# Two transformer layers with adjacency-masked multi-head attention and a feed-forward block

A Trainium2 kernel in raw Bass, and a series of changes to it. Each change is traced through the code, then its result is given.

Each of the two layers runs three phases, `project`, `attend` and `feed_forward`, and all five engines meet in `phase_barrier` between them. In `attend` PE interleaves two streams: jobs, nearly all of which score a query tile into the three banks of `ps_a` so that DVE can take the row maximum with `take_max`, and steps, which recompute the scores with the negated maximum and the mask in `ps_b` for the exponential on ACT and the product with `v_sb`. Pool turns adjacency tiles into `mask_n` and `mask_t` in the order of `mask_order`, and SP loads those tiles and `q_t` and stores the outputs. Counting semaphores order the engines: `a_scored` and `a_done` between PE and DVE, `b_scored`, `b_exped` and `pv_done` between PE and ACT, and `n_made` and `t_made` from Pool.

## The inputs

The reference program's inputs, by name, type and shape:

~~~text
x: float32 [4096, 128]
adj: int32 [4096, 4096]
L0_gnn_w_qkv: float32 [128, 384]
L0_gnn_w_proj: float32 [128, 128]
L0_gnn_b_proj: float32 [128]
L0_gnn_w1: float32 [128, 512]
L0_gnn_b1: float32 [512]
L0_gnn_w2: float32 [512, 128]
L0_gnn_b2: float32 [128]
L0_gnn_g1: float32 [128]
L0_gnn_be1: float32 [128]
L0_gnn_g2: float32 [128]
L0_gnn_be2: float32 [128]
L1_gnn_w_qkv: float32 [128, 384]
L1_gnn_w_proj: float32 [128, 128]
L1_gnn_b_proj: float32 [128]
L1_gnn_w1: float32 [128, 512]
L1_gnn_b1: float32 [512]
L1_gnn_w2: float32 [512, 128]
L1_gnn_b2: float32 [128]
L1_gnn_g1: float32 [128]
L1_gnn_be1: float32 [128]
L1_gnn_g2: float32 [128]
L1_gnn_be2: float32 [128]
~~~

## The kernel

This version passes the check below.

~~~python
from contextlib import ExitStack
import concourse.bass as bass
from concourse import mybir
ALU = mybir.AluOpType
ACT = mybir.ActivationFunctionType
AXIS = mybir.AxisListType
F32 = mybir.dt.float32
F32R = mybir.dt.float32r
BF16 = mybir.dt.bfloat16
I32 = mybir.dt.int32
U32 = mybir.dt.uint32
P = 128
N = 4096
HEADS, HD = 8, 16
PAIRS = HEADS // 2
FF = 512
LAYERS = 2
EPS = 1e-5
SCALE = HD ** -0.5
MASKED = -(2.0 ** 100)
LOWEST = -3e38
TILE = 512
NB = N // TILE
NS = TILE // P
MT = N // P
CHUNK = 1024
NC = N // CHUNK
KROWS = 3 * HD
BROWS = KROWS + 2
VW = HD + 1
A_BANKS = 3
P_SLOTS = 3
Q_SLOTS = 3
T_SLOTS = 4
LEAD = 16
JOBS, JOB_AT = [], {}
for _nb in range(NB):
    for _u in range(NS * 8 * HEADS):
        if _nb > 0 and _u == 4:
            for _p in range(PAIRS):
                JOB_AT["turn", _nb - 1, _p] = len(JOBS)
                JOBS.append(("turn", _nb - 1, _p, 0, 0))
        _q, _mb, _h = _u // (8 * HEADS), _u // HEADS % 8, _u % HEADS
        JOB_AT["score", _nb, _q, _mb, _h] = len(JOBS)
        JOBS.append(("score", _nb, _q, _mb, _h))
for _p in range(PAIRS):
    JOB_AT["turn", NB - 1, _p] = len(JOBS)
    JOBS.append(("turn", NB - 1, _p, 0, 0))
NJ = len(JOBS)
FIRST_JOBS = NS * 8 * HEADS + PAIRS + LEAD
STEPS = NB * 2 * MT
def jobs_before(t):
    nb, r = t // (2 * MT), t % (2 * MT)
    return min(FIRST_JOBS + nb * (NS * 8 * HEADS + PAIRS) + 4 * r + min(r, PAIRS), NJ)
def step_of_job(j):
    return (j - FIRST_JOBS) * 2 * MT / (NS * 8 * HEADS + PAIRS)
def chunk_jobs(nb, q, c):
    return JOB_AT["score", nb, q, 2 * c, 0], JOB_AT["score", nb, q, 2 * c + 1, HEADS - 1]
C_QK, C_V, C_PROJ, C_W1, C_W2 = 0, 1024, 1152, 1280, 1792
C_BP, C_B2, C_G1, C_BE1, C_G2, C_BE2, C_B1 = 2304, 2432, 2560, 2561, 2562, 2563, 2564
WCOLS = 2568
S_Q, S_K, S_ONES = 0, 1, 2
def gnn_kernel(nc, x, adj, adj_t, weights, signs, ident, ident_f, out):
    ctx = ExitStack()
    with ctx:
        def sb(name, shape, dt):
            return ctx.enter_context(nc.sbuf_tensor(name, shape, dt))
        def sem(name):
            return ctx.enter_context(nc.semaphore(name))
        q_dram = nc.dram_tensor("q_dram", (NB, P, PAIRS, TILE), F32, kind="Internal").ap()
        o_dram = nc.dram_tensor("attn_dram", (NB, P, 2, TILE), F32, kind="Internal").ap()
        idb = sb("idb", [P, P], BF16)
        idf = sb("idf", [P, P], F32)
        sgn = sb("sgn", [P, 4], F32)
        minus_half = sb("minus_half", [P, NS], F32)
        wts = sb("wts", [P, WCOLS], F32)
        k_t = sb("k_t", [P, PAIRS, N], F32R)
        q_t = sb("q_t", [P, Q_SLOTS, PAIRS, TILE], F32R)
        v_sb = sb("v_sb", [P, MT, HEADS * VW + 16], F32)
        adj_in = sb("adj_in", [P, 2, CHUNK], I32)
        adjt_in = sb("adjt_in", [P, T_SLOTS, TILE], I32)
        mask_n = sb("mask_n", [P, 2, CHUNK], BF16)
        spill = sb("spill", [P, A_BANKS, TILE], BF16)
        pmax = sb("pmax", [P, 2, NS * HEADS, 8], F32)
        neg = sb("neg", [P, NS * HEADS], F32)
        neg_hi = sb("neg_hi", [P, NS * HEADS], F32)
        stage = sb("stage", [P, NS * PAIRS, P], F32)
        o_sb = sb("o_sb", [P, 2, TILE], F32)
        arena = sb("arena", [P, P_SLOTS * 4 * TILE + MT * TILE // 2], F32)
        p_buf = arena[:, 0:P_SLOTS * 4 * TILE].rearrange("p (s j c) -> p s j c", s=P_SLOTS, j=4)
        mask_t = arena[:, P_SLOTS * 4 * TILE:].bitcast(BF16).rearrange("p (s c) -> p s c", s=MT)
        at = [0]
        def carve(cols):
            a = arena[:, at[0]:at[0] + cols]
            at[0] += cols
            return a
        xt = carve(2 * NS * P).rearrange("p (s t c) -> p s t c", s=2, t=NS)
        xn = carve(2 * NS * P).rearrange("p (s t c) -> p s t c", s=2, t=NS)
        xn_t = carve(2 * TILE).rearrange("p (s c) -> p s c", s=2)
        stats = carve(NS * 6).rearrange("p (t c) -> p t c", t=NS)
        mv = carve(2 * NS * 2).rearrange("p (s t c) -> p s t c", s=2, t=NS)
        ve = carve(NS)
        rstd = carve(2 * NS).rearrange("p (s t) -> p s t", s=2)
        shared = at[0]
        t1 = carve(4 * TILE).rearrange("p (s c) -> p s c", s=4)
        q_out = carve(2 * PAIRS * TILE).rearrange("p (s i c) -> p s i c", s=2, i=PAIRS)
        at[0] = shared
        o_in = carve(2 * TILE).rearrange("p (a c) -> p a c", a=2)
        rsum = carve(NS * HEADS)
        attn = carve(NS * P)
        attn_t = carve(TILE)
        x2 = carve(NS * P)
        x2_b = carve(NS * P)
        x3 = carve(NS * P)
        g_t = carve(4 * TILE).rearrange("p (f c) -> p f c", f=4)
        PS = ctx.enter_context(nc.psum_tensor("PS", [P, 8, TILE], F32))
        ps_b, ps_o, ps_a = PS[:, 0:4, :], PS[:, 4, :], PS[:, 5:8, :]
        loaded, w_here, x_copied, set_up, phase_end = (
            sem("loaded"), sem("w_here"), sem("x_copied"), sem("set_up"), sem("phase_end"))
        x_loaded = [sem("x_loaded_0"), sem("x_loaded_1")]
        var_ready, rstd_ready = sem("var_ready"), sem("rstd_ready")
        xn_ready, xn_turned, xn_kept = sem("xn_ready"), sem("xn_turned"), sem("xn_kept")
        qk_ready, t1_ready, qk_kept, v_ready, v_kept = (
            sem("qk_ready"), sem("t1_ready"), sem("qk_kept"), sem("v_ready"), sem("v_kept"))
        q_stored = [sem("q_stored_0"), sem("q_stored_1")]
        q_loaded = [sem(f"q_loaded_{i}") for i in range(Q_SLOTS)]
        adj_loaded, adjt_loaded = [sem("adj_loaded_0"), sem("adj_loaded_1")], [
            sem(f"adjt_loaded_{i}") for i in range(T_SLOTS)]
        n_clamped, n_made, t_clamped, t_made = sem("n_clamped"), sem("n_made"), sem("t_clamped"), sem("t_made")
        a_scored, a_done, neg_ready = sem("a_scored"), sem("a_done"), sem("neg_ready")
        b_scored, b_exped, pv_done, o_kept = sem("b_scored"), sem("b_exped"), sem("pv_done"), sem("o_kept")
        o_stored = [sem("o_stored_0"), sem("o_stored_1")]
        o_loaded, o_turned, attn_ready = sem("o_loaded"), sem("o_turned"), sem("attn_ready")
        attn_turned, attn_kept, proj_ready = sem("attn_turned"), sem("attn_kept"), sem("proj_ready")
        hid_ready, gelu_done, ff_ready, x3_ready, out_stored = (
            sem("hid_ready"), sem("gelu_done"), sem("ff_ready"), sem("x3_ready"), sem("out_stored"))
        def phase_barrier(eng, n):
            eng.drain().then_inc(phase_end, 1)
            eng.wait_ge(phase_end, 5 * n)
        def mask_order(ahead_n, ahead_t):
            order = []
            for nb in range(NB):
                for q in range(NS):
                    for c in range(NC):
                        order.append((step_of_job(chunk_jobs(nb, q, c)[0]) - ahead_n, "n", (nb * NS + q) * NC + c))
                for s in range(MT):
                    order.append((nb * 2 * MT + s - ahead_t, "t", nb * MT + s))
            return sorted(order)
        NCH, NTT = NB * NS * NC, NB * MT
        block = ctx.enter_context(nc.Block())
        @block.sync
        def _(sp):
            sp.dma_start(out.rearrange("(a b) c -> a (b c)", a=P), x.rearrange("(a b) c -> a (b c)", a=P)).then_inc(x_copied, 16)
            def x_rows(g):
                return out[g * TILE:(g + 1) * TILE, :].rearrange("(t p) c -> p t c", p=P)
            def load_n(L, i):
                sub, c = i // NC, i % NC
                gi = L * NCH + i
                if gi >= 2:
                    sp.wait_ge(n_made, gi - 1)
                sp.dma_start(adj_in[:, gi % 2, :], adj[sub * P:(sub + 1) * P, c * CHUNK:(c + 1) * CHUNK]).then_inc(adj_loaded[gi % 2], 16)
            def load_t(L, i):
                nb, s = i // MT, i % MT
                gi = L * NTT + i
                if gi >= T_SLOTS:
                    sp.wait_ge(t_made, gi - T_SLOTS + 1)
                sp.dma_start(adjt_in[:, gi % T_SLOTS, :],
                             adj_t[s * P:(s + 1) * P, nb * TILE:(nb + 1) * TILE]).then_inc(adjt_loaded[gi % T_SLOTS], 16)
            def load_q(L, nb):
                if nb >= Q_SLOTS:
                    sp.wait_ge(b_scored, L * 2 * STEPS + (nb - Q_SLOTS + 1) * 4 * MT)
                slot = (L * NB + nb) % Q_SLOTS
                sp.dma_start(q_t[:, slot].rearrange("p i c -> p (i c)").bitcast(F32),
                             q_dram[nb].rearrange("p i c -> p (i c)")).then_inc(q_loaded[slot], 16)
            def store_o(L, i):
                gi = L * 2 * NB + i
                sp.wait_ge(o_kept, gi + 1)
                sp.dma_start(o_dram[i // 2, :, i % 2, :], o_sb[:, gi % 2, :]).then_inc(o_stored[gi % 2], 16)
            for L in range(LAYERS):
                if L > 0:
                    sp.wait_ge(ff_ready, L * NB)
                sp.dma_start(wts[:], weights[L]).then_inc(w_here, 16)
                if L == 0:
                    sp.wait_ge(x_copied, 16)
                for g in range(NB + 2):
                    gi, gx = L * NB + g, 2 * L * NB + g
                    if g < NB:
                        if gx >= 2:
                            sp.wait_ge(xn_ready, gx - 1)
                        sp.dma_start(xt[:, gx % 2], x_rows(g)).then_inc(x_loaded[gx % 2], 16)
                    if g >= 2:
                        sp.wait_ge(qk_kept, (gi - 2) * 2 * PAIRS + PAIRS)
                        sp.dma_start(q_dram[g - 2].rearrange("p i c -> p (i c)"),
                                     q_out[:, g % 2].rearrange("p i c -> p (i c)")).then_inc(q_stored[g % 2], 16)
                sp.wait_ge(q_stored[0], (L + 1) * NB // 2 * 16)
                sp.wait_ge(q_stored[1], (L + 1) * NB // 2 * 16)
                phase_barrier(sp, 3 * L + 1)
                order = [(step - 4, kind, i) for step, kind, i in mask_order(5, 6)]
                for nb in range(NB):
                    order.append((step_of_job(JOB_AT["score", nb, 0, 0, 0]) - 12, "q", nb))
                for i in range(2 * NB):
                    order.append(((i + 1) * MT + 3, "o", i))
                for _, kind, i in sorted(order):
                    if kind == "n":
                        load_n(L, i)
                    if kind == "t":
                        load_t(L, i)
                    if kind == "q":
                        load_q(L, i)
                    if kind == "o":
                        store_o(L, i)
                sp.wait_ge(o_stored[0], (L + 1) * NB * 16)
                sp.wait_ge(o_stored[1], (L + 1) * NB * 16)
                phase_barrier(sp, 3 * L + 2)
                for g in range(NB + 1):
                    gi, gx = L * NB + g, (2 * L + 1) * NB + g
                    if g < NB:
                        if gi >= 1:
                            sp.wait_ge(o_turned, gi)
                        sp.dma_start(o_in, o_dram[g]).then_inc(o_loaded, 16)
                        sp.wait_ge(xn_ready, gx - 1)
                        if g >= 1:
                            sp.wait_ge(x3_ready, gi - 1)
                        sp.dma_start(xt[:, gx % 2], x_rows(g)).then_inc(x_loaded[gx % 2], 16)
                    if g >= 1:
                        sp.wait_ge(x3_ready, gi)
                        sp.dma_start(x_rows(g - 1), x3.rearrange("p (t c) -> p t c", t=NS)).then_inc(out_stored, 16)
                sp.wait_ge(out_stored, (L + 1) * NB * 16)
                phase_barrier(sp, 3 * L + 3)
        @block.tensor
        def _(pe):
            pe.wait_ge(set_up, 2)
            def turn_normed(gx):
                pe.wait_ge(xn_ready, gx + 1)
                if gx >= 2:
                    pe.wait_ge(xn_kept, gx - 1)
                for t in range(NS):
                    mm = pe.transpose(PS[:, gx % 2, t * P:(t + 1) * P], xn[:, gx % 2, t, :], idf[:])
                mm.then_inc(xn_turned, 1)
            def project_group(gi, gx):
                pe.wait_ge(xn_kept, gx + 1)
                for i in range(2 * PAIRS):
                    k = gi * 2 * PAIRS + i
                    if k >= 4:
                        pe.wait_ge(qk_kept, k - 3)
                    pe.matmul(PS[:, 2 + i % 4, :], wts[:, C_QK + i * P:C_QK + (i + 1) * P], xn_t[:, gx % 2, :],
                              start=True, stop=True).then_inc(qk_ready, 1)
                if gi >= 2:
                    pe.wait_ge(v_kept, gi - 1)
                for t in range(NS):
                    mm = pe.matmul(PS[:, 6 + gi % 2, t * P:(t + 1) * P], xn_t[:, gx % 2, t * P:(t + 1) * P],
                                   wts[:, C_V:C_PROJ], start=True, stop=True)
                mm.then_inc(v_ready, 1)
            def project(L):
                turn_normed(2 * L * NB)
                for g in range(NB):
                    gi, gx = L * NB + g, 2 * L * NB + g
                    if g + 1 < NB:
                        turn_normed(gx + 1)
                    project_group(gi, gx)
            def a_job(L, j):
                kind, nb, q, mb, h = JOBS[j]
                base = L * NJ
                bank = ps_a[:, j % A_BANKS, :]
                if j >= A_BANKS:
                    pe.wait_ge(a_done, base + j - A_BANKS + 1)
                if kind == "score":
                    if q == 0 and mb == 0 and h == 0:
                        pe.wait_ge(q_loaded[(L * NB + nb) % Q_SLOTS], ((L * NB + nb) // Q_SLOTS + 1) * 16)
                    pair, r0 = h // 2, 64 * (h % 2)
                    pe.matmul(bank, q_t[r0:r0 + KROWS, (L * NB + nb) % Q_SLOTS, pair, q * P:(q + 1) * P],
                              k_t[r0:r0 + KROWS, pair, mb * TILE:(mb + 1) * TILE], start=True, stop=True).then_inc(a_scored, 1)
                else:
                    pair = q
                    if pair == 0:
                        pe.wait_ge(neg_ready, L * NB + nb + 1)
                    for t in range(NS):
                        mm = pe.transpose(bank[:, t * P:(t + 1) * P], stage[:, t * PAIRS + pair, :], idf[:])
                    mm.then_inc(a_scored, 1)
            def gather_v(L, t):
                quad, s = t // MT % 2, t % MT
                pe.wait_ge(b_exped, L * 2 * STEPS + 2 * t + 2)
                if s == 0:
                    done = L * 2 * NB + t // MT
                    if done > 0:
                        pe.wait_ge(o_kept, done)
                for j in range(4):
                    h = 4 * quad + j
                    mm = pe.matmul(ps_o[32 * j:32 * j + 32, :], v_sb[:, s, h * VW:h * VW + 32],
                                   p_buf[:, t % P_SLOTS, j, :], start=s == 0, stop=s == MT - 1, skip_group_check=True)
                mm.then_inc(pv_done, 1)
            def b_step(L, t):
                nb, quad, s = t // (2 * MT), t // MT % 2, t % MT
                jobs = range(jobs_before(t), jobs_before(t + 1))
                for half in range(2):
                    pair = 2 * quad + half
                    k = 2 * t + half
                    if k >= 2:
                        pe.wait_ge(b_exped, L * 2 * STEPS + k - 1)
                    if s == 0:
                        pe.wait_ge(a_done, L * NJ + JOB_AT["turn", nb, pair] + 1)
                    for hh in range(2):
                        r0 = 64 * hh
                        pe.matmul(ps_b[:, 2 * half + hh, :], k_t[r0:r0 + BROWS, pair, s * P:(s + 1) * P],
                                  q_t[r0:r0 + BROWS, (L * NB + nb) % Q_SLOTS, pair, :], start=True, stop=False)
                pe.wait_ge(t_made, L * NTT + nb * MT + s + 1)
                for half in range(2):
                    for hh in range(2):
                        mm = pe.matmul(ps_b[:, 2 * half + hh, :], idb[:], mask_t[:, s, :], start=False, stop=True)
                    mm.then_inc(b_scored, 1)
                if t > 0:
                    gather_v(L, t - 1)
                for j in jobs:
                    a_job(L, j)
            def attend(L):
                for j in range(FIRST_JOBS):
                    a_job(L, j)
                for t in range(STEPS):
                    b_step(L, t)
                gather_v(L, STEPS - 1)
            def turn_o(gi):
                pe.wait_ge(o_loaded, (gi + 1) * 16)
                if gi > 0:
                    pe.wait_ge(attn_kept, gi)
                    pe.wait_ge(x3_ready, gi - 1 if gi > 1 else 0)
                for t in range(NS):
                    for half in range(2):
                        i = 2 * t + half
                        mm = pe.transpose(PS[:, 1 + i // 4, (i % 4) * P:(i % 4 + 1) * P],
                                          o_in[:, half, t * P:(t + 1) * P], idf[:])
                mm.then_inc(o_turned, 1)
            def turn_attn(gi):
                pe.wait_ge(attn_ready, gi + 1)
                for t in range(NS):
                    mm = pe.transpose(PS[:, 1, t * P:(t + 1) * P], attn[:, t * P:(t + 1) * P], idf[:])
                mm.then_inc(attn_turned, 1)
            def project_attn(gi):
                pe.wait_ge(attn_kept, gi + 1)
                for t in range(NS):
                    mm = pe.matmul(PS[:, 2, t * P:(t + 1) * P], attn_t[:, t * P:(t + 1) * P],
                                   wts[:, C_PROJ:C_W1], start=True, stop=True)
                mm.then_inc(proj_ready, 1)
            def turn_normed_2(gx):
                pe.wait_ge(xn_ready, gx + 1)
                pe.wait_ge(xn_kept, gx)
                for t in range(NS):
                    mm = pe.transpose(PS[:, 0, t * P:(t + 1) * P], xn[:, gx % 2, t, :], idf[:])
                mm.then_inc(xn_turned, 1)
            def hidden(gi, gx, f):
                if f == 0:
                    pe.wait_ge(xn_kept, gx + 1)
                if gi > 0:
                    pe.wait_ge(gelu_done, gi * 4 - 3 + f)
                pe.matmul(PS[:, 4 + f, :], wts[:, C_W1 + f * P:C_W1 + (f + 1) * P], xn_t[:, gx % 2, :],
                          start=True, stop=True).then_inc(hid_ready, 1)
            def second_layer(gi):
                pe.wait_ge(gelu_done, gi * 4 + 4)
                if gi > 0:
                    pe.wait_ge(x3_ready, gi)
                for t in range(NS):
                    for f in range(4):
                        mm = pe.matmul(PS[:, 3, t * P:(t + 1) * P], g_t[:, f, t * P:(t + 1) * P],
                                       wts[:, C_W2 + f * P:C_W2 + (f + 1) * P], start=f == 0, stop=f == 3)
                mm.then_inc(ff_ready, 1)
            def feed_forward(L):
                turn_o(L * NB)
                turn_attn(L * NB)
                project_attn(L * NB)
                for g in range(NB):
                    gi, gx = L * NB + g, (2 * L + 1) * NB + g
                    turn_normed_2(gx)
                    if g + 1 < NB:
                        turn_o(gi + 1)
                    for f in range(3):
                        hidden(gi, gx, f)
                    if g + 1 < NB:
                        turn_attn(gi + 1)
                    hidden(gi, gx, 3)
                    if g + 1 < NB:
                        project_attn(gi + 1)
                    second_layer(gi)
            for L in range(LAYERS):
                pe.wait_ge(w_here, 16 * (L + 1))
                project(L)
                phase_barrier(pe, 3 * L + 1)
                attend(L)
                phase_barrier(pe, 3 * L + 2)
                feed_forward(L)
                phase_barrier(pe, 3 * L + 3)
        @block.scalar
        def _(act):
            act.dma_start(idb[:], ident).then_inc(loaded, 16)
            act.dma_start(idf[:], ident_f).then_inc(loaded, 16)
            act.dma_start(sgn[:], signs).then_inc(loaded, 16)
            act.wait_ge(loaded, 48)
            act.drain().then_inc(set_up, 1)
            def keep_normed(gx, bank, scale_col, bias_col):
                act.wait_ge(xn_turned, gx + 1)
                nc.scalar.activation(xn_t[:, gx % 2, :], PS[:, bank, :], ACT.Identity, bias=wts[:, bias_col:bias_col + 1],
                                     scale=wts[:, scale_col:scale_col + 1]).then_inc(xn_kept, 1)
            def round_qk(gi):
                for i in range(2 * PAIRS):
                    k = gi * 2 * PAIRS + i
                    act.wait_ge(qk_ready, k + 1)
                    if k >= 4:
                        act.wait_ge(qk_kept, k - 3)
                    dst = t1[:, i % 4, :].bitcast(F32R)
                    if i < PAIRS:
                        nc.scalar.activation(dst, PS[:, 2 + i % 4, :], ACT.Copy).then_inc(t1_ready, 1)
                    else:
                        nc.scalar.activation(dst, PS[:, 2 + i % 4, :], ACT.Identity, bias=sgn[:, S_ONES:S_ONES + 1],
                                             scale=1.0).then_inc(t1_ready, 1)
            def keep_v(gi, g):
                act.wait_ge(v_ready, gi + 1)
                nc.scalar.activation(
                    v_sb[:, g * NS:(g + 1) * NS, 0:HEADS * VW].rearrange("p t (h d) -> p t h d", d=VW)[:, :, :, 0:HD],
                    PS[:, 6 + gi % 2, :].rearrange("p (t h d) -> p t h d", t=NS, d=HD), ACT.Copy).then_inc(v_kept, 1)
            def project(L):
                keep_normed(2 * L * NB, 0, C_G1, C_BE1)
                for g in range(NB):
                    gi, gx = L * NB + g, 2 * L * NB + g
                    if g + 1 < NB:
                        if g >= 1:
                            act.wait_ge(v_ready, gi)
                        keep_normed(gx + 1, (gx + 1) % 2, C_G1, C_BE1)
                    round_qk(gi)
                    keep_v(gi, g)
            def exp_pair(L, t, half):
                k = L * 2 * STEPS + 2 * t + half
                act.wait_ge(b_scored, k + 1)
                if half == 0 and t >= P_SLOTS:
                    act.wait_ge(pv_done, L * STEPS + t - P_SLOTS + 1)
                nc.scalar.activation(p_buf[:, t % P_SLOTS, 2 * half:2 * half + 2, :], ps_b[:, 2 * half:2 * half + 2, :],
                                     ACT.Exp, scale=SCALE).then_inc(b_exped, 1)
            def keep_o(L, i):
                gi = L * 2 * NB + i
                act.wait_ge(pv_done, L * STEPS + (i + 1) * MT)
                if gi >= 2:
                    act.wait_ge(o_stored[gi % 2], gi // 2 * 16)
                nc.scalar.copy(o_sb[:, gi % 2, :], ps_o[:, :]).then_inc(o_kept, 1)
            def attend(L):
                for t in range(STEPS):
                    exp_pair(L, t, 0)
                    if t > 1 and t % MT == 1:
                        keep_o(L, t // MT - 1)
                    exp_pair(L, t, 1)
                keep_o(L, 2 * NB - 1)
            def keep_attn(gi):
                act.wait_ge(attn_turned, gi + 1)
                if gi > 0:
                    act.wait_ge(proj_ready, gi)
                nc.scalar.copy(attn_t, PS[:, 1, :]).then_inc(attn_kept, 1)
            def gelu(gi, f):
                if f == 0 and gi > 0:
                    act.wait_ge(ff_ready, gi)
                act.wait_ge(hid_ready, gi * 4 + f + 1)
                nc.scalar.activation(g_t[:, f, :], PS[:, 4 + f, :], ACT.Gelu_apprx_tanh,
                                     bias=wts[:, C_B1 + f:C_B1 + f + 1]).then_inc(gelu_done, 1)
            def feed_forward(L):
                keep_attn(L * NB)
                for g in range(NB):
                    gi, gx = L * NB + g, (2 * L + 1) * NB + g
                    keep_normed(gx, 0, C_G2, C_BE2)
                    for f in range(3):
                        gelu(gi, f)
                    if g + 1 < NB:
                        keep_attn(gi + 1)
                    gelu(gi, 3)
            for L in range(LAYERS):
                act.wait_ge(w_here, 16 * (L + 1))
                project(L)
                phase_barrier(act, 3 * L + 1)
                attend(L)
                phase_barrier(act, 3 * L + 2)
                feed_forward(L)
                phase_barrier(act, 3 * L + 3)
        @block.vector
        def _(dve):
            dve.memset(minus_half[:], -0.5)
            dve.memset(stage[:], 0.0)
            dve.memset(v_sb[:], 0.0)
            dve.drain()
            dve.memset(v_sb[:, :, 0:HEADS * VW].rearrange("p t (h d) -> p t h d", d=VW)[:, :, :, HD:VW], 1.0)
            dve.drain().then_inc(set_up, 1)
            def norm_stats(src, gx):
                for t in range(NS):
                    dve.bn_stats(stats[:, t, :], src[:, t, :])
                dve.drain()
                for t in range(NS):
                    last = dve.bn_aggr(mv[:, gx % 2, t, :], stats[:, t, :])
                last.then_inc(var_ready, 1)
                dve.drain()
            def norm_rows(src, gx):
                dve.wait_ge(rstd_ready, gx + 1)
                if gx >= 2:
                    dve.wait_ge(xn_turned, gx - 1)
                for t in range(NS):
                    last = dve.tensor_scalar(xn[:, gx % 2, t, :], src[:, t, :], mv[:, gx % 2, t, 0:1],
                                             rstd[:, gx % 2, t:t + 1], ALU.subtract, ALU.mult)
                last.then_inc(xn_ready, 1)
            def split_qk(gi, g):
                for i in range(2 * PAIRS):
                    k = gi * 2 * PAIRS + i
                    dve.wait_ge(t1_ready, k + 1)
                    if i < PAIRS:
                        if i == 0 and gi >= 2:
                            dve.wait_ge(q_stored[g % 2], gi // 2 * 16)
                        dst, col = q_out[:, g % 2, i, :].bitcast(F32R), S_Q
                    else:
                        dst, col = k_t[:, i - PAIRS, g * TILE:(g + 1) * TILE], S_K
                    dve.scalar_tensor_tensor(dst, t1[:, i % 4, :], sgn[:, col:col + 1], PS[:, 2 + i % 4, :],
                                             ALU.mult, ALU.add).then_inc(qk_kept, 1)
            def project(L):
                gx0 = 2 * L * NB
                dve.wait_ge(x_loaded[gx0 % 2], (gx0 // 2 + 1) * 16)
                norm_stats(xt[:, gx0 % 2], gx0)
                for g in range(NB):
                    gi, gx = L * NB + g, gx0 + g
                    norm_rows(xt[:, gx % 2], gx)
                    if g + 1 < NB:
                        dve.wait_ge(x_loaded[(gx + 1) % 2], ((gx + 1) // 2 + 1) * 16)
                        norm_stats(xt[:, (gx + 1) % 2], gx + 1)
                    if g >= 1:
                        split_qk(gi - 1, g - 1)
                split_qk(L * NB + NB - 1, NB - 1)
            def take_max(L, j):
                kind, nb, q, mb, h = JOBS[j]
                if h == 0 and mb % 2 == 0:
                    dve.wait_ge(n_made, L * NCH + (nb * NS + q) * NC + mb // 2 + 1)
                ca = L * NCH + (nb * NS + q) * NC + mb // 2
                dve.wait_ge(a_scored, L * NJ + j + 1)
                dve.tensor_tensor_reduce(spill[:, j % A_BANKS, :], ps_a[:, j % A_BANKS, :],
                                         mask_n[:, ca % 2, (mb % 2) * TILE:(mb % 2 + 1) * TILE],
                                         1.0, LOWEST, ALU.add, ALU.max,
                                         pmax[:, nb % 2, q * HEADS + h, mb:mb + 1]).then_inc(a_done, 1)
            def split_neg(L, nb):
                dve.drain()
                dve.tensor_reduce(neg[:], pmax[:, nb % 2], AXIS.X, ALU.max, negate=True)
                dve.drain()
                dve.tensor_copy(neg_hi[:].bitcast(F32R), neg[:])
                dve.drain()
                rows = stage[:].rearrange("p g (a c) -> p g a c", a=2)
                hi, lo = rows[:, :, :, KROWS:KROWS + 1], rows[:, :, :, KROWS + 1:KROWS + 2]
                dve.tensor_copy(hi, neg_hi[:].rearrange("p (g a c) -> p g a c", a=2, c=1))
                dve.tensor_tensor(lo, neg[:].rearrange("p (g a c) -> p g a c", a=2, c=1),
                                  neg_hi[:].rearrange("p (g a c) -> p g a c", a=2, c=1), ALU.subtract)
                dve.drain().then_inc(neg_ready, 1)
            def add_neg(L, j):
                _, nb, pair, _, _ = JOBS[j]
                dve.wait_ge(a_scored, L * NJ + j + 1)
                rows = q_t[:, (L * NB + nb) % Q_SLOTS, pair, :]
                dve.tensor_tensor(rows, ps_a[:, j % A_BANKS, :], rows.bitcast(F32), ALU.add).then_inc(a_done, 1)
            def attend(L):
                for j in range(NJ):
                    if JOBS[j][0] == "score":
                        take_max(L, j)
                        if JOBS[j][2:] == (NS - 1, 7, HEADS - 1):
                            split_neg(L, JOBS[j][1])
                    else:
                        add_neg(L, j)
            x2v = x2.rearrange("p (t c) -> p t c", t=NS)
            def row_bias(col):
                return wts[:, col:col + P].rearrange("p (a c) -> p a c", a=1).broadcast_to([P, NS, P])
            def normalise(gi):
                dve.wait_ge(o_turned, gi + 1)
                rows = PS[:, 1:3, :].rearrange("p b (g d) -> p (b g) d", d=32)
                sums = rsum.rearrange("p (g d) -> p g d", d=1)
                dve.reciprocal(sums, rows[:, :, HD:HD + 1])
                dve.drain()
                if gi > 0:
                    dve.wait_ge(attn_turned, gi)
                dve.tensor_tensor(attn.rearrange("p (g d) -> p g d", d=HD), rows[:, :, 0:HD],
                                  sums.broadcast_to([P, NS * HEADS, HD]), ALU.mult).then_inc(attn_ready, 1)
            def first_half(gi, gx):
                normalise(gi)
                dve.wait_ge(x_loaded[gx % 2], (gx // 2 + 1) * 16)
                dve.tensor_tensor(x2v, xt[:, gx % 2], row_bias(C_BP), ALU.add)
                dve.drain()
                dve.wait_ge(proj_ready, gi + 1)
                dve.tensor_tensor(x2, PS[:, 2, :], x2, ALU.add)
                dve.drain()
                norm_stats(x2v, gx)
                norm_rows(x2v, gx)
            def add_output_bias():
                dve.tensor_tensor(x2_b.rearrange("p (t c) -> p t c", t=NS), x2v, row_bias(C_B2), ALU.add)
                dve.drain()
            def second_half(gi):
                dve.wait_ge(ff_ready, gi + 1)
                if gi > 0:
                    dve.wait_ge(out_stored, gi * 16)
                dve.tensor_tensor(x3, PS[:, 3, :], x2_b, ALU.add).then_inc(x3_ready, 1)
                dve.drain()
            def feed_forward(L):
                first_half(L * NB, (2 * L + 1) * NB)
                add_output_bias()
                for g in range(NB - 1):
                    first_half(L * NB + g + 1, (2 * L + 1) * NB + g + 1)
                    second_half(L * NB + g)
                    add_output_bias()
                second_half(L * NB + NB - 1)
            for L in range(LAYERS):
                dve.wait_ge(w_here, 16 * (L + 1))
                project(L)
                phase_barrier(dve, 3 * L + 1)
                attend(L)
                phase_barrier(dve, 3 * L + 2)
                feed_forward(L)
                phase_barrier(dve, 3 * L + 3)
        @block.gpsimd
        def _(pool):
            pool.wait_ge(set_up, 2)
            def rstds(gx0):
                for g in range(NB):
                    gx = gx0 + g
                    pool.wait_ge(var_ready, gx + 1)
                    pool.tensor_scalar(ve, mv[:, gx % 2, :, 1], EPS, None, ALU.add)
                    pool.drain()
                    if gx >= 2:
                        pool.wait_ge(xn_ready, gx - 1)
                    pool.tensor_tensor(rstd[:, gx % 2, :], ve, minus_half[:], ALU.pow).then_inc(rstd_ready, 1)
                    pool.drain()
            def mask_rows(L, i):
                gi = L * NCH + i
                pool.wait_ge(adj_loaded[gi % 2], (gi // 2 + 1) * 16)
                pool.tensor_scalar(adj_in[:, gi % 2, :], adj_in[:, gi % 2, :].bitcast(U32), 1.0, 0.0,
                                   ALU.min, ALU.max).then_inc(n_clamped, 1)
                if i >= 2:
                    j = i - 2
                    pool.wait_ge(a_done, L * NJ + chunk_jobs(j // NC // NS, j // NC % NS, j % NC)[1] + 1)
                pool.wait_ge(n_clamped, gi + 1)
                pool.tensor_scalar(mask_n[:, gi % 2, :], adj_in[:, gi % 2, :], -MASKED, MASKED,
                                   ALU.mult, ALU.add).then_inc(n_made, 1)
            def mask_keys(L, i):
                gi = L * NTT + i
                nb, s = i // MT, i % MT
                slot = gi % T_SLOTS
                pool.wait_ge(adjt_loaded[slot], (gi // T_SLOTS + 1) * 16)
                pool.tensor_scalar(adjt_in[:, slot, :], adjt_in[:, slot, :].bitcast(U32), 1.0, 0.0,
                                   ALU.min, ALU.max).then_inc(t_clamped, 1)
                if nb > 0:
                    pool.wait_ge(b_scored, L * 2 * STEPS + 2 * ((nb - 1) * 2 * MT + MT + s) + 2)
                pool.wait_ge(t_clamped, gi + 1)
                pool.tensor_scalar(mask_t[:, s, :], adjt_in[:, slot, :], -MASKED, MASKED,
                                   ALU.mult, ALU.add).then_inc(t_made, 1)
            def masks(L):
                for _, kind, i in mask_order(5, 6):
                    if kind == "n":
                        mask_rows(L, i)
                    else:
                        mask_keys(L, i)
            for L in range(LAYERS):
                rstds(2 * L * NB)
                phase_barrier(pool, 3 * L + 1)
                masks(L)
                phase_barrier(pool, 3 * L + 2)
                rstds((2 * L + 1) * NB)
                phase_barrier(pool, 3 * L + 3)
def kernel(**inputs):
    import numpy as np
    import ml_dtypes
    import concourse.bacc as bacc
    from concourse.bass_utils import run_bass_kernel_spmd
    nc = bacc.Bacc("TRN2", target_bir_lowering=False, num_devices=1, dynamic_dma_scratch_size=1024)
    arrays, aps = {}, {}
    def give(name, a):
        a = np.ascontiguousarray(a)
        arrays[f"in_{name}"] = a
        aps[name] = nc.dram_tensor(f"in_{name}", a.shape, mybir.dt.from_np(a.dtype), kind="ExternalInput").ap()
        return aps[name]
    give("x", inputs["x"])
    give("adj", inputs["adj"])
    give("adj_t", np.asarray(inputs["adj"]).T)
    def packed(l):
        w = {n: np.asarray(inputs[f"L{l}_gnn_{n}"]) for n in (
            "w_qkv", "w_proj", "b_proj", "w1", "b1", "w2", "b2", "g1", "be1", "g2", "be2")}
        a = np.zeros((P, WCOLS), np.float32)
        for i in range(2 * PAIRS):
            for hh in range(2):
                first = i // PAIRS * P + (2 * (i % PAIRS) + hh) * HD
                for part in range(3):
                    at = C_QK + i * P + hh * 64 + part * HD
                    a[:, at:at + HD] = w["w_qkv"][:, first:first + HD]
        a[:, C_V:C_PROJ] = w["w_qkv"][:, 2 * P:3 * P]
        a[:, C_PROJ:C_W1] = w["w_proj"]
        a[:, C_W1:C_W2] = w["w1"]
        a[:, C_W2:C_BP] = w["w2"].reshape(4, P, P).transpose(1, 0, 2).reshape(P, FF)
        a[:, C_BP:C_B2] = w["b_proj"][None, :]
        a[:, C_B2:C_G1] = w["b2"][None, :]
        for col, n in ((C_G1, "g1"), (C_BE1, "be1"), (C_G2, "g2"), (C_BE2, "be2")):
            a[:, col] = w[n]
        a[:, C_B1:C_B1 + 4] = w["b1"].reshape(4, P).T
        return a
    weights = [give(f"weights_{l}", packed(l)) for l in range(LAYERS)]
    signs = np.zeros((2, 64, 4), np.float32)
    signs[:, 2 * HD:3 * HD, S_Q] = -1.0
    signs[:, HD:2 * HD, S_K] = -1.0
    signs[:, KROWS:BROWS, S_K] = 1.0
    signs[:, KROWS:BROWS, S_ONES] = 1.0
    sgn = give("signs", signs.reshape(P, 4))
    ident = give("ident", np.eye(P, dtype=ml_dtypes.bfloat16))
    ident_f = give("ident_f", np.eye(P, dtype=np.float32))
    out = nc.dram_tensor("out_dram", (N, P), F32, kind="ExternalOutput").ap()
    gnn_kernel(nc, aps["x"], aps["adj"], aps["adj_t"], weights, sgn, ident, ident_f, out)
    r = run_bass_kernel_spmd(nc, [arrays], core_ids=[0])
    return r.results[0]["out_dram"]
~~~

## The check

Each version is built for the chip and then run in the instruction-level simulator with its race detector on. The run must end, and the outputs must be finite and agree with the reference within bounds. A version can fail by a data race (a PSUM bank conflict among them), a semaphore race, a deadlock, NaN or inf, wrong values, a read of memory that it has not written, or a refusal by the build. The simulator fills memory that was never written with NaN and refuses most reads of bytes that still belong to an earlier tile.

## Change 1, to the kernel above

This one passes the check and is taken as given; a later change starts from it.

~~~diff
--- before.py
+++ after.py
@@ -289,6 +289,15 @@
                     mm = pe.matmul(ps_o[32 * j:32 * j + 32, :], v_sb[:, s, h * VW:h * VW + 32],
                                    p_buf[:, t % P_SLOTS, j, :], start=s == 0, stop=s == MT - 1, skip_group_check=True)
                 mm.then_inc(pv_done, 1)
+            def score_b(L, t, j):
+                nb, quad, s = t // (2 * MT), t // MT % 2, t % MT
+                r0, pair = 64 * (j % 2), 2 * quad + j // 2
+                return pe.matmul(ps_b[:, j, :], k_t[r0:r0 + BROWS, pair, s * P:(s + 1) * P],
+                                 q_t[r0:r0 + BROWS, (L * NB + nb) % Q_SLOTS, pair, :], start=True, stop=False)
+            def add_mask(s, j, part):
+                r0 = 64 * part
+                return pe.matmul(ps_b[:, j, :], idb[r0:r0 + 64, :], mask_t[r0:r0 + 64, s, :],
+                                 start=False, stop=part != j % 2)
             def b_step(L, t):
                 nb, quad, s = t // (2 * MT), t // MT % 2, t % MT
                 jobs = range(jobs_before(t), jobs_before(t + 1))
~~~

## Change 2, to the kernel above

~~~diff
--- before.py
+++ after.py
@@ -303,15 +303,15 @@
                         r0 = 64 * hh
                         pe.matmul(ps_b[:, 2 * half + hh, :], k_t[r0:r0 + BROWS, pair, s * P:(s + 1) * P],
                                   q_t[r0:r0 + BROWS, (L * NB + nb) % Q_SLOTS, pair, :], start=True, stop=False)
-                pe.wait_ge(t_made, L * NTT + nb * MT + s + 1)
-                for half in range(2):
+                    for j in jobs[2 * half:2 * half + 2 + half]:
+                        a_job(L, j)
+                    if half == 0:
+                        pe.wait_ge(t_made, L * NTT + nb * MT + s + 1)
                     for hh in range(2):
                         mm = pe.matmul(ps_b[:, 2 * half + hh, :], idb[:], mask_t[:, s, :], start=False, stop=True)
                     mm.then_inc(b_scored, 1)
                 if t > 0:
                     gather_v(L, t - 1)
-                for j in jobs:
-                    a_job(L, j)
             def attend(L):
                 for j in range(FIRST_JOBS):
                     a_job(L, j)
~~~

The change issues each step's jobs between the score matmuls and the mask matmuls of its two halves, and moves the `t_made` wait behind the first half's jobs. Two things are to be checked: whether no wait inside `a_job` depends on a `b_scored` increment issued only after it, and whether the two slices of `jobs` issue every job once and in order.

`a_job` waits on `a_done`, on `q_loaded` and, for turns, on `neg_ready`. `a_done` and `neg_ready` come from DVE, which in `attend` waits only on `a_scored` and `n_made`. `n_made` comes from Pool, where `mask_keys` calls can stand ahead of the needed `mask_rows`. For a job of step t, `mask_order` puts ahead only calls that first serve step t + 2 or earlier, and from block 1 on each waits for `b_scored` of the step 32 before that. A `store_o` ahead on SP needs only steps before t - 8. `load_q` of block nb waits for the scores of block nb - 3, while the first job reading it stands in step 59 of block nb - 2. No wait needs the mask matmuls of step t.

`jobs_before` grows by 5 in a block's first four steps, then by 4, and by 0 once it reaches `NJ`. The slices `jobs[0:2]` and `jobs[2:5]` take 2 + 3, 2 + 2 or none, in ascending order. The jobs write PSUM banks 5 to 7 and leave the open groups in banks 0 to 3 alone, and the `t_made` wait still precedes every read of `mask_t`.

Verdict: it passes the check.

Result: the version passed the check.

## Change 3, on top of change 1

This one passes the check and is taken as given; some later changes start from it.

~~~diff
--- before.py
+++ after.py
@@ -128,6 +128,7 @@
             sem(f"adjt_loaded_{i}") for i in range(T_SLOTS)]
         n_clamped, n_made, t_clamped, t_made = sem("n_clamped"), sem("n_made"), sem("t_clamped"), sem("t_made")
         a_scored, a_done, neg_ready = sem("a_scored"), sem("a_done"), sem("neg_ready")
+        half_added = sem("half_added")
         b_scored, b_exped, pv_done, o_kept = sem("b_scored"), sem("b_exped"), sem("pv_done"), sem("o_kept")
         o_stored = [sem("o_stored_0"), sem("o_stored_1")]
         o_loaded, o_turned, attn_ready = sem("o_loaded"), sem("o_turned"), sem("attn_ready")
@@ -230,6 +231,7 @@
         @block.tensor
         def _(pe):
             pe.wait_ge(set_up, 2)
+            added = [0]
             def turn_normed(gx):
                 pe.wait_ge(xn_ready, gx + 1)
                 if gx >= 2:
@@ -298,29 +300,39 @@
                 r0 = 64 * part
                 return pe.matmul(ps_b[:, j, :], idb[r0:r0 + 64, :], mask_t[r0:r0 + 64, s, :],
                                  start=False, stop=part != j % 2)
+            def apart(mine):
+                return any(JOBS[j][0] == "turn" or JOBS[j][4] % 2 for j in mine)
             def b_step(L, t):
                 nb, quad, s = t // (2 * MT), t // MT % 2, t % MT
                 jobs = range(jobs_before(t), jobs_before(t + 1))
+                pe.wait_ge(t_made, L * NTT + nb * MT + s + 1)
                 for half in range(2):
                     pair = 2 * quad + half
                     k = 2 * t + half
+                    mine = jobs[2 * half:2 * half + 2 + half]
                     if k >= 2:
                         pe.wait_ge(b_exped, L * 2 * STEPS + k - 1)
                     if s == 0:
                         pe.wait_ge(a_done, L * NJ + JOB_AT["turn", nb, pair] + 1)
                     for hh in range(2):
-                        r0 = 64 * hh
-                        pe.matmul(ps_b[:, 2 * half + hh, :], k_t[r0:r0 + BROWS, pair, s * P:(s + 1) * P],
-                                  q_t[r0:r0 + BROWS, (L * NB + nb) % Q_SLOTS, pair, :], start=True, stop=False)
-                pe.wait_ge(t_made, L * NTT + nb * MT + s + 1)
-                for half in range(2):
-                    for hh in range(2):
-                        mm = pe.matmul(ps_b[:, 2 * half + hh, :], idb[:], mask_t[:, s, :], start=False, stop=True)
-                    mm.then_inc(b_scored, 1)
+                        score_b(L, t, 2 * half + hh)
+                    if len(mine) >= 2:
+                        add_mask(s, 2 * half, 0)
+                        add_mask(s, 2 * half + 1, 1).then_inc(half_added, 1)
+                        added[0] += 1
+                        for j in mine:
+                            a_job(L, j)
+                        pe.wait_ge(half_added, added[0])
+                        add_mask(s, 2 * half + 1, 0)
+                        add_mask(s, 2 * half, 1).then_inc(b_scored, 1)
+                    else:
+                        for j in mine:
+                            a_job(L, j)
+                        for hh in range(2):
+                            mm = pe.matmul(ps_b[:, 2 * half + hh, :], idb[:], mask_t[:, s, :], start=False, stop=True)
+                        mm.then_inc(b_scored, 1)
                 if t > 0:
                     gather_v(L, t - 1)
-                for j in jobs:
-                    a_job(L, j)
             def attend(L):
                 for j in range(FIRST_JOBS):
                     a_job(L, j)
~~~

## Change 4, on top of change 2

~~~diff
--- before.py
+++ after.py
@@ -49,11 +49,11 @@
 NJ = len(JOBS)
 FIRST_JOBS = NS * 8 * HEADS + PAIRS + LEAD
 STEPS = NB * 2 * MT
-def jobs_before(t):
-    nb, r = t // (2 * MT), t % (2 * MT)
-    return min(FIRST_JOBS + nb * (NS * 8 * HEADS + PAIRS) + 4 * r + min(r, PAIRS), NJ)
+def jobs_of(t):
+    first = FIRST_JOBS + 4 * t
+    return [j for j in range(first, first + 4)]
 def step_of_job(j):
-    return (j - FIRST_JOBS) * 2 * MT / (NS * 8 * HEADS + PAIRS)
+    return (j - FIRST_JOBS) / 4
 def chunk_jobs(nb, q, c):
     return JOB_AT["score", nb, q, 2 * c, 0], JOB_AT["score", nb, q, 2 * c + 1, HEADS - 1]
 C_QK, C_V, C_PROJ, C_W1, C_W2 = 0, 1024, 1152, 1280, 1792
@@ -80,7 +80,7 @@
         adj_in = sb("adj_in", [P, 2, CHUNK], I32)
         adjt_in = sb("adjt_in", [P, T_SLOTS, TILE], I32)
         mask_n = sb("mask_n", [P, 2, CHUNK], BF16)
-        spill = sb("spill", [P, A_BANKS, TILE], BF16)
+        spill = sb("spill", [P, 2, TILE], BF16)
         pmax = sb("pmax", [P, 2, NS * HEADS, 8], F32)
         neg = sb("neg", [P, NS * HEADS], F32)
         neg_hi = sb("neg_hi", [P, NS * HEADS], F32)
@@ -291,7 +291,7 @@
                 mm.then_inc(pv_done, 1)
             def b_step(L, t):
                 nb, quad, s = t // (2 * MT), t // MT % 2, t % MT
-                jobs = range(jobs_before(t), jobs_before(t + 1))
+                jobs = jobs_of(t)
                 for half in range(2):
                     pair = 2 * quad + half
                     k = 2 * t + half
@@ -303,8 +303,9 @@
                         r0 = 64 * hh
                         pe.matmul(ps_b[:, 2 * half + hh, :], k_t[r0:r0 + BROWS, pair, s * P:(s + 1) * P],
                                   q_t[r0:r0 + BROWS, (L * NB + nb) % Q_SLOTS, pair, :], start=True, stop=False)
-                    for j in jobs[2 * half:2 * half + 2 + half]:
-                        a_job(L, j)
+                    for j in jobs[2 * half:2 * half + 2]:
+                        if j < NJ:
+                            a_job(L, j)
                     if half == 0:
                         pe.wait_ge(t_made, L * NTT + nb * MT + s + 1)
                     for hh in range(2):
@@ -529,7 +530,7 @@
                     dve.wait_ge(n_made, L * NCH + (nb * NS + q) * NC + mb // 2 + 1)
                 ca = L * NCH + (nb * NS + q) * NC + mb // 2
                 dve.wait_ge(a_scored, L * NJ + j + 1)
-                dve.tensor_tensor_reduce(spill[:, j % A_BANKS, :], ps_a[:, j % A_BANKS, :],
+                dve.tensor_tensor_reduce(spill[:, j % 2, :], ps_a[:, j % A_BANKS, :],
                                          mask_n[:, ca % 2, (mb % 2) * TILE:(mb % 2 + 1) * TILE],
                                          1.0, LOWEST, ALU.add, ALU.max,
                                          pmax[:, nb % 2, q * HEADS + h, mb:mb + 1]).then_inc(a_done, 1)
~~~

The change gives every step four jobs through `jobs_of`, adapts `step_of_job`, and cuts `spill` from three slots to two. Two things are to be checked: whether each block's turn jobs are issued before the step whose `a_done` wait needs them, and whether reuse of a `spill` slot two jobs later is ordered behind its earlier write.

`jobs_of(t)` starts at 276 + 4t, so 276 + 256 * nb jobs precede the first step of block nb. The turn of pair 0 is job 260 * (nb + 1) for blocks 0 to 6. The margin is 16 jobs at block 0 and loses 4 per block, so at block 4 job 1300 belongs to step 256 itself, behind that step's wait for `a_done` of 1301. This place fails, but not before step 256.

`take_max` writes `spill[:, j % 2, :]`, so jobs 0 and 2 share a slot. Job 2 waits for `a_scored` of 3, raised by its own matmul, and `a_job` waits for `a_done` only `if j >= A_BANKS`, from job 3 on. Later jobs wait for `a_done` of j - 2, which covers jobs through j - 3 and leaves out job j - 2. No drain or semaphore orders the second write of `spill` behind the first. This happens in the loop over `FIRST_JOBS`, before any step. No printed line reads `spill`, so a chip's results would not suffer, but the race detector refuses the pair.

Verdict: it fails with a data race.

Result: the version failed with a data race.

~~~text
RaceCondition: Single-core race (core 0)
WRITE(spill) without proper synchronization with prior op WRITE(spill) which is DVE instruction #165, but this WRITE is only synchronized with DVE instructions through #164.
Prior Instruction I-34385 : DVE TENSOR_TENSOR_REDUCE_ADD_MAX wait:S[a_scored]>=1 out=[dt.bfloat16@spill_set:[[1024, 128], [1, 512]], dt.float32@pmax_set:[[512, 128], [1, 1]]] in=[dt.float32@PS_set+2560:[[4096, 128], [1, 512]], dt.bfloat16@mask_n_set:[[2048, 128], [1, 512]], -300000000000000000000000000000000000000, 1] isa_opcode=174 verify=True op_name=TENSOR_TENSOR_REDUCE_ADD_MAX rd1_en=True subdim=0 shape=CustomDveShape.TTSS imm2=0.0 row=1 perf_max=0 stateful=False 
[cut]
~~~

## Change 5, on top of change 2

~~~diff
--- before.py
+++ after.py
@@ -49,11 +49,11 @@
 NJ = len(JOBS)
 FIRST_JOBS = NS * 8 * HEADS + PAIRS + LEAD
 STEPS = NB * 2 * MT
-def jobs_before(t):
-    nb, r = t // (2 * MT), t % (2 * MT)
-    return min(FIRST_JOBS + nb * (NS * 8 * HEADS + PAIRS) + 4 * r + min(r, PAIRS), NJ)
+def jobs_of(t):
+    first = FIRST_JOBS + 4 * t
+    return [j for j in range(first, first + 4)]
 def step_of_job(j):
-    return (j - FIRST_JOBS) * 2 * MT / (NS * 8 * HEADS + PAIRS)
+    return (j - FIRST_JOBS) / 4
 def chunk_jobs(nb, q, c):
     return JOB_AT["score", nb, q, 2 * c, 0], JOB_AT["score", nb, q, 2 * c + 1, HEADS - 1]
 C_QK, C_V, C_PROJ, C_W1, C_W2 = 0, 1024, 1152, 1280, 1792
@@ -291,7 +291,7 @@
                 mm.then_inc(pv_done, 1)
             def b_step(L, t):
                 nb, quad, s = t // (2 * MT), t // MT % 2, t % MT
-                jobs = range(jobs_before(t), jobs_before(t + 1))
+                jobs = jobs_of(t)
                 for half in range(2):
                     pair = 2 * quad + half
                     k = 2 * t + half
@@ -303,8 +303,9 @@
                         r0 = 64 * hh
                         pe.matmul(ps_b[:, 2 * half + hh, :], k_t[r0:r0 + BROWS, pair, s * P:(s + 1) * P],
                                   q_t[r0:r0 + BROWS, (L * NB + nb) % Q_SLOTS, pair, :], start=True, stop=False)
-                    for j in jobs[2 * half:2 * half + 2 + half]:
-                        a_job(L, j)
+                    for j in jobs[2 * half:2 * half + 2]:
+                        if j < NJ:
+                            a_job(L, j)
                     if half == 0:
                         pe.wait_ge(t_made, L * NTT + nb * MT + s + 1)
                     for hh in range(2):
~~~

The change replaces `jobs_before` with `jobs_of`, which gives every step four jobs, and adapts `step_of_job` to that rate. Two things are to be checked: whether for every `nb` the turn jobs are issued before `b_step` waits for them on `a_done`, and whether the order from `step_of_job` lets the mask and `q_t` loads proceed without a cycle of waits.

`jobs_of(t)` starts at 276 + 4t, so 276 + 256 * nb jobs are issued before block nb's first step. `JOB_AT["turn", nb, 0]` is 260 * (nb + 1) for these blocks. The margin is 16, 12, 8 and 4 jobs for blocks 0 to 3, and 0 for block 4: jobs 0 to 1299 are out, and the turn is job 1300.

`step_of_job` now gives each job's own step. A chunk's `mask_rows` stands five steps ahead and waits for a job at least 17 earlier, more than four steps back. `load_q` of block 5, due at step 243, needs `b_scored` only through step 191. These orders hold no cycle.

The circle is at the first place. In step 256 of layer 0, `s == 0` and PE waits for `a_done` of 1301. DVE has served 1300 jobs and stands in `add_neg` for job 1300, waiting for `a_scored` of 1301. That increment belongs to job 1300, which step 256 issues behind PE's wait. Neither engine can move.

Verdict: it deadlocks.

Result: the version deadlocked.

~~~text
DeadlockException: Deadlock detected!
simulate(): machine quiescent with 21 timeline(s) still parked — deadlock:
  core 0 I-29730: parked on SemWait { wait: SyncWait { sync_type: semaphore, id: 135, ant_name: Some("b_scored"), wait_mode: sem_ge_imm, wait_value: Some(513), wait_reg: None }, receive_overhead_ns: 4 }
  core 0 I-37105: parked on SemWait { wait: SyncWait { sync_type: semaphore, id: 132, ant_name: Some("a_scored"), wait_mode: sem_ge_imm, wait_value: Some(1301), wait_reg: None }, receive_overhead_ns: 7 }
  core 0 I-37107: parked on DeviceAcquire { device: Engine { engine: DVE, component: WAIT_STAGE }, role: OTHER, parts: DeviceParts { mask: 65535, mode: 0 } }
  core 0 I-37109: parked on DeviceAcquire { device: Engine { engine: DVE, component: WAIT_STAGE }, role: OTHER, parts: DeviceParts { mask: 65535, mode: 0 } }
[cut]
~~~

## Change 6, on top of change 2

~~~diff
--- before.py
+++ after.py
@@ -312,6 +312,8 @@
                     mm.then_inc(b_scored, 1)
                 if t > 0:
                     gather_v(L, t - 1)
+                for j in jobs:
+                    a_job(L, j)
             def attend(L):
                 for j in range(FIRST_JOBS):
                     a_job(L, j)
~~~

The change adds a loop over `jobs` after `gather_v` at the end of `b_step`, beside the slices already issued in the two halves. Two things are to be checked: whether each job raises `a_scored` exactly once, as the counts in `take_max` and `add_neg` require, and whether a bank of `ps_a` is rewritten only after its reader has finished.

The halves already issue `jobs[0:2]` and `jobs[2:5]`, and every `a_job` raises `a_scored` once. In step 0 of layer 0, jobs 276 to 280 bring `a_scored` to 281, and the new loop issues the same five again. `take_max` of job 281 waits for 282, a count that the repeat of job 276 supplies. The counts are broken.

Job j writes `ps_a[:, j % A_BANKS, :]`, so jobs 276 and 279 share PSUM bank 5. Job 279 has h = 3 and operands from row 64; job 276 has h = 0 and operands from row 0. The repeat of job 276 waits only for `a_done` of 274, which had to be reached before its first issue, while the reader of job 279 brings `a_done` to 280. The Trainium skill's page "PSUM — Partial Sum Buffer" states that different row tiles cannot access one bank at the same time and that software must synchronise them. Here nothing does. The conflict lies in the repeated write itself, before its increment can mislead DVE.

Verdict: it fails with a data race.

Result: the version failed with a data race.

~~~text
PsumBankConflict: PSUM bank conflict (core 0): PE WRITE(PS) and the earlier PE WRITE(PS) both use PSUM bank 5, partitions 0-31, and nothing orders them: the earlier instruction is PE instruction #426 and engine PE is only synchronized with PE instructions through #420. PSUM collision: two Tensor Engine matmuls from different row tiles (stationary operands at SBUF partitions 64 and 0, tiling mode 64x128) write the same PSUM bank quadrant (partitions 0-127 and 0-127) without ordering. The PE array runs different row tiles of one tiling mode concurrently; on trn2 this is NRT error 1004 (PSUM_COLLISION) at 4 or more fp32 columns per matmul and silently wrong sums at 1-2 columns. Order the two with a semaphore wait, or put them on different banks. (neuron-cc's scheduler fences such pairs, in a pass concourse does not run; Tile serializes the accesses to each PSUM bank.)
[cut]
~~~

## Change 7, on top of change 3

~~~diff
--- before.py
+++ after.py
@@ -128,7 +128,6 @@
             sem(f"adjt_loaded_{i}") for i in range(T_SLOTS)]
         n_clamped, n_made, t_clamped, t_made = sem("n_clamped"), sem("n_made"), sem("t_clamped"), sem("t_made")
         a_scored, a_done, neg_ready = sem("a_scored"), sem("a_done"), sem("neg_ready")
-        half_added = sem("half_added")
         b_scored, b_exped, pv_done, o_kept = sem("b_scored"), sem("b_exped"), sem("pv_done"), sem("o_kept")
         o_stored = [sem("o_stored_0"), sem("o_stored_1")]
         o_loaded, o_turned, attn_ready = sem("o_loaded"), sem("o_turned"), sem("attn_ready")
@@ -231,7 +230,6 @@
         @block.tensor
         def _(pe):
             pe.wait_ge(set_up, 2)
-            added = [0]
             def turn_normed(gx):
                 pe.wait_ge(xn_ready, gx + 1)
                 if gx >= 2:
@@ -316,13 +314,11 @@
                         pe.wait_ge(a_done, L * NJ + JOB_AT["turn", nb, pair] + 1)
                     for hh in range(2):
                         score_b(L, t, 2 * half + hh)
-                    if len(mine) >= 2:
+                    if apart(mine):
                         add_mask(s, 2 * half, 0)
-                        add_mask(s, 2 * half + 1, 1).then_inc(half_added, 1)
-                        added[0] += 1
+                        add_mask(s, 2 * half + 1, 1)
                         for j in mine:
                             a_job(L, j)
-                        pe.wait_ge(half_added, added[0])
                         add_mask(s, 2 * half + 1, 0)
                         add_mask(s, 2 * half, 1).then_inc(b_scored, 1)
                     else:
~~~

The change removes `half_added` with its wait and chooses the split mask additions by `apart(mine)` instead of by the length of `mine`. Two things are to be checked: whether the two row halves' matmuls into one bank of `ps_b` stay ordered without a semaphore, and whether the jobs for which `apart` returns true separate both pairs of `add_mask` calls.

In step 0 of layer 0, half 0, `mine` holds jobs 276 and 277 with h = 0 and 1, so `apart(mine)` is true. `add_mask(s, 2 * half + 1, 1)` then writes bank 1 of `ps_b` from row 64, and after the jobs `add_mask(s, 2 * half + 1, 0)` writes the same bank from row 0. Both cover all 128 partitions and 512 columns. The Trainium skill's page "PSUM — Partial Sum Buffer" states that different row tiles must not access one bank at the same time and that software has to see to it. Standing on one queue does not separate them, and no semaphore remains on the first of the two.

The jobs between them write `ps_a`, banks 5 and 6. Their only waits are for `a_done` of 274 and 275, raised for jobs whose matmuls were issued before step 0. They say nothing about the `add_mask` calls of this half. So the jobs put instructions between the two pairs but no wait, and the two writes of bank 1 are unordered.

Verdict: it fails with a data race.

Result: the version failed with a data race.

~~~text
PsumBankConflict: PSUM bank conflict (core 0): PE WRITE(PS) and the earlier PE WRITE(PS) both use PSUM bank 1, partitions 0-31, and nothing orders them: the earlier instruction is PE instruction #420 and engine PE is only synchronized with PE instructions through #415. PSUM collision: two Tensor Engine matmuls from different row tiles (stationary operands at SBUF partitions 64 and 0, tiling mode 64x128) write the same PSUM bank quadrant (partitions 0-127 and 0-127) without ordering. The PE array runs different row tiles of one tiling mode concurrently; on trn2 this is NRT error 1004 (PSUM_COLLISION) at 4 or more fp32 columns per matmul and silently wrong sums at 1-2 columns. Order the two with a semaphore wait, or put them on different banks. (neuron-cc's scheduler fences such pairs, in a pass concourse does not run; Tile serializes the accesses to each PSUM bank.)
[cut]
~~~

## Change 8, on top of change 2

~~~diff
--- before.py
+++ after.py
@@ -303,8 +303,9 @@
                         r0 = 64 * hh
                         pe.matmul(ps_b[:, 2 * half + hh, :], k_t[r0:r0 + BROWS, pair, s * P:(s + 1) * P],
                                   q_t[r0:r0 + BROWS, (L * NB + nb) % Q_SLOTS, pair, :], start=True, stop=False)
-                    for j in jobs[2 * half:2 * half + 2 + half]:
-                        a_job(L, j)
+                    for j in jobs[2 * half:2 * half + 2]:
+                        if j < NJ:
+                            a_job(L, j)
                     if half == 0:
                         pe.wait_ge(t_made, L * NTT + nb * MT + s + 1)
                     for hh in range(2):
~~~

The change takes two jobs in each half of `b_step`, where the second half took up to three, and guards each call with `j < NJ`. Two things are to be checked: whether the two slices cover every job that `jobs_before` assigns to a step, and whether `a_scored` reaches the counts that `take_max` and `add_neg` wait for.

`jobs_before` assigns 5 jobs to each of the first four steps of blocks 0 to 6, through `min(r, PAIRS)`. The slices are `jobs[0:2]` and `jobs[2:4]`, so the fifth is never issued: 280, 285 and 290 in steps 0, 1 and 2. The guard `j < NJ` is always true, since `jobs_before` is capped at `NJ`.

Each issued job raises `a_scored` once, so before job j with d jobs dropped it stands at j - d, and `a_done` can rise no further. `a_job` waits for `a_done` of j - 2. With d = 1 or 2 this still passes, although `take_max` of job 280 then reads a bank that still holds job 277; output values are compared only after the run ends.

At step 3, d = 3. Its first job, 291, waits for `a_done` of 289. `a_scored` is 288, so DVE has served jobs 0 to 287 and waits in `take_max` of job 288 for `a_scored` of 289. The next increment would come from job 291, behind PE's own wait. The circle is closed.

Verdict: it deadlocks.

Result: the version deadlocked.

~~~text
DeadlockException: Deadlock detected!
simulate(): machine quiescent with 48 timeline(s) still parked — deadlock:
  core 0 I-154: parked on SemWait { wait: SyncWait { sync_type: semaphore, id: 131, ant_name: Some("t_made"), wait_mode: sem_ge_imm, wait_value: Some(10), wait_reg: None }, receive_overhead_ns: 0 }
  core 0 I-2727: parked on DeviceAcquire { device: Engine { engine: PE, component: WAIT_STAGE }, role: OTHER, parts: DeviceParts { mask: 65535, mode: 0 } }
  core 0 I-2727: parked on SemWait { wait: SyncWait { sync_type: semaphore, id: 133, ant_name: Some("a_done"), wait_mode: sem_ge_imm, wait_value: Some(289), wait_reg: None }, receive_overhead_ns: 29 }
  core 0 I-2729: parked on DeviceAcquire { device: Engine { engine: PE, component: WAIT_STAGE }, role: OTHER, parts: DeviceParts { mask: 65535, mode: 0 } }
[cut]
~~~

## Change 9, on top of change 3

~~~diff
--- before.py
+++ after.py
@@ -300,12 +300,9 @@
                 r0 = 64 * part
                 return pe.matmul(ps_b[:, j, :], idb[r0:r0 + 64, :], mask_t[r0:r0 + 64, s, :],
                                  start=False, stop=part != j % 2)
-            def apart(mine):
-                return any(JOBS[j][0] == "turn" or JOBS[j][4] % 2 for j in mine)
             def b_step(L, t):
                 nb, quad, s = t // (2 * MT), t // MT % 2, t % MT
                 jobs = range(jobs_before(t), jobs_before(t + 1))
-                pe.wait_ge(t_made, L * NTT + nb * MT + s + 1)
                 for half in range(2):
                     pair = 2 * quad + half
                     k = 2 * t + half
~~~

The change deletes the helper `apart` and the `t_made` wait at the head of `b_step`. Two things are to be checked: whether every matmul that reads `mask_t[:, s, :]` is ordered behind the `mask_keys` write of that slot, and whether no remaining line of the tensor block calls `apart`.

`mask_t` is a view of `arena`; `mask_keys` on Pool writes its slots and raises `t_made`. In the version it starts from, the deleted line is the only `t_made` wait of the tensor block. In step 0 of layer 0, `add_mask(s, 2 * half, 0)` reads slot 0. The highest `a_done` count that PE has waited for by then is 273, in job 275. That reaches Pool through DVE's wait at job 256, `n_made` of 17, the mask of chunk 16. In `mask_order` chunk 16 has key -9.9, `mask_keys` of row 0 has -6, and chunk 17, first needed by job 276, has -5. The write of slot 0 thus follows the last Pool work that PE is known to be behind, and the matmul reads `arena` with no order against that write.

`b_step` chooses by `if len(mine) >= 2:`, and no line of the tensor block calls `apart`, so that deletion is harmless. The missing wait alone makes the read a race.

Verdict: it fails with a data race.

Result: the version failed with a data race.

~~~text
RaceCondition: Single-core race (core 0)
READ(arena) without proper synchronization with prior op WRITE(arena) which is Pool instruction #57, but this READ is only synchronized with Pool instructions through #55.
Prior Instruction I-48337 :  PL TensorScalarPtr wait:S[t_clamped]>=1 out=[dt.bfloat16@arena_set+12288:[[28672, 128], [1, 512]]] in=[dt.int32@adjt_in_set:[[2048, 128], [1, 512]], 1267650600228229400000000000000, -1267650600228229400000000000000] op0=AluOpType.mult reverse0=False op1=AluOpType.add reverse1=False apply_transpose=False is_tensor_scalar_addr=False is_scalar_tensor_tensor=False is_tensor_tensor_scan=False negate_second_output=False  update:S[t_made]++1
[cut]
~~~
